# Rescheduling the interleaving of attention steps, expert-tile slots, layernorm statistics and top-k routing across the five engines

A Trainium2 kernel in raw Bass, reviewed for correctness before it was run.

## The reference

~~~python
import numpy as np
import jax
import jax.numpy as jnp
def _softmax(x, axis=-1):
    return jax.nn.softmax(x, axis=axis)
def _gelu(x):
    return jax.nn.gelu(x, approximate=True)
def _silu(x):
    return jax.nn.silu(x)
def _sigmoid(x):
    return jax.nn.sigmoid(x)
def _layernorm(x, axis=-1, eps=1e-05):
    m = jnp.mean(x, axis=axis, keepdims=True)
    v = jnp.var(x, axis=axis, keepdims=True)
    return (x - m) / jnp.sqrt(v + eps)
def _scatter_add(tgt, idx, src, axis=0):
    return tgt.at[idx].add(src)
def _segment_sum(src, seg, n):
    return jax.ops.segment_sum(src, seg, n)
kernel_name = 'mk_adaln_ffn_d1_seqx_r4_560e10'
def setup_inputs(seed: int=0):
    np.random.seed(seed)
    _w = jnp.asarray
    def _rec_inputs():
        import jax
        import jax.numpy as jnp
        _rk = jax.random.key(seed)
        x = 0.5 + 0.2887 * jax.random.normal(jax.random.fold_in(_rk, 1), (16, 256, 256), jnp.float32)
        _lenS = 256 - jax.random.randint(jax.random.fold_in(_rk, 7), (16,), 0, max(1, 256 // 4) + 1, jnp.int32)
        _lenS2 = 256 - jax.random.randint(jax.random.fold_in(_rk, 8), (16,), 0, max(1, 256 // 4) + 1, jnp.int32)
        condB_zX = jax.random.uniform(jax.random.fold_in(_rk, 11), (16,), jnp.float32, 0.0, 0.983423)
        condB_zY = jax.random.uniform(jax.random.fold_in(_rk, 12), (16,), jnp.float32, 0.0, 0.979075)
        condB_zR = jax.random.uniform(jax.random.fold_in(_rk, 13), (16,), jnp.float32, 0.0, 0.9968)
        return (x, condB_zX, condB_zY, condB_zR)
    x, condB_zX, condB_zY, condB_zR = _rec_inputs()
    def _L0_cond_setup():
        import jax, jax.numpy as jnp
        import numpy as np
        key = jax.random.key(seed)
        k1, k2, k3, k4 = jax.random.split(key, 4)
        B, H, W = (64, 256, 256)
        return {'y': jax.random.uniform(k1, (B, H, W), dtype=jnp.float32), 'zX': jax.random.uniform(k2, (B, 1), dtype=jnp.float32), 'zY': jax.random.uniform(k3, (B, 1), dtype=jnp.float32), 'zR': jax.random.uniform(k4, (B, 1), dtype=jnp.float32), 'dx': 1, 'dy': 1}
    _L0_cond_all = _L0_cond_setup()
    _L0_cond_in = {k: v for k, v in _L0_cond_all.items() if k in ()}
    del _L0_cond_all
    def _L0_ffn_setup():
        import jax, jax.numpy as jnp
        import numpy as np
        S, B, H = (512, 1, 256)
        N_HEADS = 16
        HEAD_DIM = H // N_HEADS
        E, K, F = (8, 2, 512)
        EPS = 1e-05
        def layernorm(x, w, b):
            mu = jnp.mean(x, axis=-1, keepdims=True)
            var = jnp.mean(jnp.square(x - mu), axis=-1, keepdims=True)
            return (x - mu) * jax.lax.rsqrt(var + EPS) * w + b
        key = jax.random.key(seed)
        ks = jax.random.split(key, 8)
        std = 0.02
        return {'x': jax.random.normal(ks[0], (S, B, H), dtype=jnp.float32), 'ln1_w': jnp.ones((H,), jnp.float32), 'ln1_b': jnp.zeros((H,), jnp.float32), 'in_proj_w': jax.random.normal(ks[1], (3 * H, H), jnp.float32) * std, 'in_proj_b': jnp.zeros((3 * H,), jnp.float32), 'out_proj_w': jax.random.normal(ks[2], (H, H), jnp.float32) * std, 'out_proj_b': jnp.zeros((H,), jnp.float32), 'ln2_w': jnp.ones((H,), jnp.float32), 'ln2_b': jnp.zeros((H,), jnp.float32), 'router_w': jax.random.normal(ks[3], (E, H), jnp.float32) * std, 'w1': jax.random.normal(ks[4], (E, H, F), jnp.float32) * std, 'w2': jax.random.normal(ks[5], (E, F, H), jnp.float32) * std}
    _L0_ffn_all = _L0_ffn_setup()
    _L0_ffn_in = {k: v for k, v in _L0_ffn_all.items() if k in ('ln1_w', 'ln1_b', 'in_proj_w', 'in_proj_b', 'out_proj_w', 'out_proj_b', 'ln2_w', 'ln2_b', 'router_w', 'w1', 'w2')}
    del _L0_ffn_all
    return {'x': x, 'condB_zX': condB_zX, 'condB_zY': condB_zY, 'condB_zR': condB_zR, 'L0_ffn_ln1_w': _L0_ffn_in['ln1_w'], 'L0_ffn_ln1_b': _L0_ffn_in['ln1_b'], 'L0_ffn_in_proj_w': _L0_ffn_in['in_proj_w'], 'L0_ffn_in_proj_b': _L0_ffn_in['in_proj_b'], 'L0_ffn_out_proj_w': _L0_ffn_in['out_proj_w'], 'L0_ffn_out_proj_b': _L0_ffn_in['out_proj_b'], 'L0_ffn_ln2_w': _L0_ffn_in['ln2_w'], 'L0_ffn_ln2_b': _L0_ffn_in['ln2_b'], 'L0_ffn_router_w': _L0_ffn_in['router_w'], 'L0_ffn_w1': _L0_ffn_in['w1'], 'L0_ffn_w2': _L0_ffn_in['w2']}
def reference(x, condB_zX, condB_zY, condB_zR, L0_ffn_ln1_w, L0_ffn_ln1_b, L0_ffn_in_proj_w, L0_ffn_in_proj_b, L0_ffn_out_proj_w, L0_ffn_out_proj_b, L0_ffn_ln2_w, L0_ffn_ln2_b, L0_ffn_router_w, L0_ffn_w1, L0_ffn_w2):
    import jax
    import jax.numpy as jnp
    def _L0_cond_ref(y, zX, zY, zR, dx, dy):
        import jax, jax.numpy as jnp
        import numpy as np
        yp_x = jnp.pad(y, ((0, 0), (0, 0), (1, 1)), mode='reflect')
        lap_x = (yp_x[:, :, :-2] - 2.0 * y + yp_x[:, :, 2:]) / (dx * dx)
        yp_y = jnp.pad(y, ((0, 0), (1, 1), (0, 0)), mode='reflect')
        lap_y = (yp_y[:, :-2, :] - 2.0 * y + yp_y[:, 2:, :]) / (dy * dy)
        du_dt = zX[:, :, None] * lap_x + zY[:, :, None] * lap_y + zR[:, :, None] * y * (1.0 - y)
        return du_dt
    def _L0_ffn_ref(x, ln1_w, ln1_b, in_proj_w, in_proj_b, out_proj_w, out_proj_b, ln2_w, ln2_b, router_w, w1, w2):
        import jax, jax.numpy as jnp
        import numpy as np
        S, B, H = (512, 1, 256)
        N_HEADS = 16
        HEAD_DIM = H // N_HEADS
        E, K, F = (8, 2, 512)
        EPS = 1e-05
        def layernorm(x, w, b):
            mu = jnp.mean(x, axis=-1, keepdims=True)
            var = jnp.mean(jnp.square(x - mu), axis=-1, keepdims=True)
            return (x - mu) * jax.lax.rsqrt(var + EPS) * w + b
        s, b, h = x.shape
        hn = layernorm(x, ln1_w, ln1_b)
        qkv = hn @ in_proj_w.T + in_proj_b
        q, k, v = jnp.split(qkv, 3, axis=-1)
        q = q.reshape(s, b, N_HEADS, HEAD_DIM)
        k = k.reshape(s, b, N_HEADS, HEAD_DIM)
        v = v.reshape(s, b, N_HEADS, HEAD_DIM)
        scores = jnp.einsum('sbnd,tbnd->bnst', q, k) / np.sqrt(HEAD_DIM)
        causal = jnp.tril(jnp.ones((s, s), bool))
        scores = jnp.where(causal[None, None], scores, -jnp.inf)
        probs = jax.nn.softmax(scores, axis=-1)
        attn = jnp.einsum('bnst,tbnd->sbnd', probs, v).reshape(s, b, h)
        attn = attn @ out_proj_w.T + out_proj_b
        x1 = x + attn
        hn2 = layernorm(x1, ln2_w, ln2_b).reshape(s * b, h)
        logits = hn2 @ router_w.T
        rp = jax.nn.softmax(logits, axis=-1)
        topw, topi = jax.lax.top_k(rp, K)
        gates = jnp.sum(jax.nn.one_hot(topi, E, dtype=hn2.dtype) * topw[..., None], axis=1)
        hmid = jax.nn.gelu(jnp.einsum('th,ehf->tef', hn2, w1), approximate=False)
        y = jnp.einsum('tef,efh->th', hmid * gates[:, :, None], w2)
        return x1 + y.reshape(s, b, h)
    x = x + _L0_ffn_ref(_L0_cond_ref(x, condB_zX[:, None], condB_zY[:, None], condB_zR[:, None], 1, 1), L0_ffn_ln1_w, L0_ffn_ln1_b, L0_ffn_in_proj_w, L0_ffn_in_proj_b, L0_ffn_out_proj_w, L0_ffn_out_proj_b, L0_ffn_ln2_w, L0_ffn_ln2_b, L0_ffn_router_w, L0_ffn_w1, L0_ffn_w2)
    return x
_drawn_inputs = setup_inputs
def setup_inputs(seed=0):
    import zlib
    import numpy as np
    out = dict(_drawn_inputs(seed))
    spreads = {'L0_ffn_ln1_w': (1.0, 0.6),
     'L0_ffn_ln1_b': (0.0, 0.559),
     'L0_ffn_in_proj_b': (0.0, 0.1),
     'L0_ffn_out_proj_b': (0.0, 0.1),
     'L0_ffn_ln2_w': (1.0, 0.6),
     'L0_ffn_ln2_b': (0.0, 0.8)}
    factors = {}
    for name, (base, spread) in spreads.items():
        noise = np.random.default_rng([zlib.crc32(name.encode()), seed]).standard_normal(out[name].shape)
        drawn = base * np.exp(spread * noise) if base else spread * noise
        out[name] = jnp.asarray(drawn.astype(out[name].dtype))
    for name, factor in factors.items():
        out[name] = (out[name] * factor).astype(out[name].dtype)
    return out
~~~

## The kernel before

This version passed the check below.

Parts that the change does not touch are left out, as marked.

~~~python
from contextlib import ExitStack
import concourse.bass as bass
from concourse import mybir
P = 128
F32 = mybir.dt.float32
F32R = mybir.dt.float32r
BF16 = mybir.dt.bfloat16
I32 = mybir.dt.int32
U32 = mybir.dt.uint32
ALU = mybir.AluOpType
ACT = mybir.ActivationFunctionType
AX = mybir.AxisListType.X
EPS = 1e-5
def adaln_moe_block(nc, x, zX, zY, zR, ln1_w, ln1_b, in_w, in_b, out_w, out_b, ln2_w, ln2_b,
                    router_w, w1, w2, out):
    S, B, H = x.shape
    NH, D = 16, H // 16
    E, _, F = w1.shape
    HC, FC = H // P, F // P
    G = B // P * S
    ENDS = (12, 24, G)
    GROUPS = [range(a, b) for a, b in zip((0,) + ENDS, ENDS)]
    NG = len(GROUPS)
    GMAX = max(len(r) for r in GROUPS)
    NTILES = [2 * len(r) + E - 1 for r in GROUPS]
    FIRST = [sum(NTILES[:r]) for r in range(NG + 1)]
    ALL = FIRST[NG]
    SCALE = float(D) ** -0.5
    DU = 5
    TP = 4
    NPV = 3
    ctx = ExitStack()
    with ctx:
        def sb(name, shape, dt=F32):
            return ctx.enter_context(nc.sbuf_tensor(name, shape, dt))
        def psum(name):
            return ctx.enter_context(nc.psum_tensor(name, [P, 512], F32))
        def sem(name):
            return ctx.enter_context(nc.semaphore(name))
        def pair(name):
            return [sem(f"{name}{i}") for i in range(2)]
        hn2_d = nc.dram_tensor("hn2_d", [P, G, H], F32).ap()
        x1_d = nc.dram_tensor("x1_d", [P, G, H], F32).ap()
        xs_d = nc.dram_tensor("xs_d", [ALL * P, H], F32).ap()
        ys_d = nc.dram_tensor("ys_d", [ALL * P, H], F32).ap()
# ... lines 46 to 109 left out
        NC = 4
# ... lines 111 to 116 left out
        gbuf = kv[:, 0:2 * NC, :].rearrange("p (i k) h -> p i k h", k=2)
        x1buf = kv[:, 8:8 + NC, :]
        xbuf = kv[:, 12:12 + NC, :]
        obuf = kv[:, 16:16 + NC, :]
        NPIECE = [(g % S) // TP + 1 for g in range(G)]
        PIECES = [sum(NPIECE[:g]) for g in range(G + 1)]
        NPLACES = 2 + S // TP
        ROUTE = {GROUPS[r][-1] + 2: r for r in range(NG - 1)}
        SCATTER = {}
        for g, r in ROUTE.items():
            for i, step in enumerate(GROUPS[r]):
                SCATTER[g + 1 + i // NPLACES, i % NPLACES] = step
        PLACES = {0: (), 1: (0,), 2: (0, 2), 3: (0, 1, 3), 4: (0, 1, 3, 4)}
        COUNTS = dict(zip(range(S, G + 2), [2, 2, 2, 2, 2, 2, 3, 3, 3, 3, 3, 2, 4, 4, 4, 4, 1, 1]))
        SLOTS = {}
        at = -1
        for g, k in COUNTS.items():
            for place in PLACES[k]:
                SLOTS[g, place] = at
                at += 1
        LEFT = range(at, ALL)
        TAIL = LEFT[2]
        COMBINE = FIRST[NG - 1] + 2
        def group_of(j):
            return [r for r in range(NG) if j >= FIRST[r]][-1]
        QKV_EARLY = 6
        ZT = 5
        ZEROS = [(t, min(ZT, FIRST[r + 1] - t), r) for r in range(NG) for t in range(FIRST[r], FIRST[r + 1], ZT)]
        ZERO_FROM = 2
        W2_FROM = 6
        def rows_left(g, n):
            return n - n // 2 if g >= S else n
        LOOPS = (ALL - 2 - (TAIL + 2)) // 2
        def rt(i, n, k=1):
            return qk_prod[:, 0, i * GMAX * E:(i * GMAX + k * n) * E]
        def half_of(g):
            return g // S, g % S
        block = ctx.enter_context(nc.Block())
        @block.sync
        def _(sp):
            def col(a):
                return a.rearrange("(k p) -> p k", p=P)
            for i, a in enumerate((zX, zY, zR)):
                sp.dma_start(z[:, i, :], a.rearrange("(o n) -> o n", o=1).to_broadcast([P, S])).then_inc(s["z_in"], 16)
# ... lines 161 to 180 left out
            for i, a in enumerate((ln1_w, ln1_b, ln2_w, ln2_b)):
                sp.dma_start(ln[:, i, :], col(a), allow_slow_non_contiguous=True).then_inc(s["params_in"], 16)
            sp.dma_start(braw[:, 0:3, :], in_b.rearrange("(o t h) -> o t h", o=1, h=H)).then_inc(s["bias_in"], 16)
            sp.dma_start(braw[:, 3:4, :], out_b.rearrange("(o t h) -> o t h", o=1, h=H)).then_inc(s["bias_in"], 16)
# ... lines 185 to 200 left out
            def rows_back(g):
                i = g % 2
                sp.wait_ge(hn2_stored[i], 16 * (g // 2 + 1))
                if g >= 2:
                    sp.wait_ge(scattered[i], 32 * (g // 2))
                sp.dma_start(rows[:, i, :], hn2_d[:, g, :]).then_inc(rows_in[i], 16)
            def slot(j):
                if j == -1:
                    tile_in(0)
                    tile_in(1)
                if j + 3 < ALL:
                    tile_in(j + 3)
            def place(g, n):
                if (g, n) in SLOTS:
                    slot(SLOTS[g, n])
                if (g, n) in SCATTER:
                    step = SCATTER[g, n]
                    if step == 0:
                        rows_back(0)
                        rows_back(1)
                    rows_back(step + 2)
            for g in range(-3, G + 2):
                if 2 <= g + 4 < G:
                    load(g + 4)
                if 2 <= g + 3 < E:
                    stage_w1(g + 3)
                if 0 <= g - ZERO_FROM < len(ZEROS):
# ... lines 228 to 236 left out
                if g - 2 >= 0:
                    sp.wait_ge(s["xhat2"], g - 1)
                    sp.dma_start(hn2_d[:, g - 2, :], hn[:, 1, g % 2, :]).then_inc(hn2_stored[g % 2], 16)
                place(g, 0)
                if 0 <= g - 1 < G:
                    sp.wait_ge(s["x1_ready"], g)
                    sp.dma_start(x1_d[:, g - 1, :], x1[:, (g - 1) % 2, :]).then_inc(x1_stored[(g - 1) % 2], 16)
                for n in range(1, NPLACES):
                    place(g, n)
            left = list(LEFT)
            while left[0] < TAIL:
                slot(left.pop(0))
            for step in GROUPS[NG - 1]:
                if step + 2 < G:
# ... lines 251 to 279 left out
        def _(pool):
# ... lines 281 to 292 left out
            link(pool.tensor_tensor(alpha[:, 0, :], alpha[:, 0, :], z[:, 2, :], ALU.add))
            pool.tensor_scalar(alpha[:, 1, :], z[:, 2, :], -1.0, None, ALU.mult).then_inc(s["alpha_ready"], 1)
            def later_constants():
                link(pool.memset(ones_b[:, :], 1.0))
# ... lines 297 to 309 left out
            def neighbours(g):
# ... lines 311 to 313 left out
                link(pool.tensor_tensor(xud[:, i, 0, :], xud[:, i, 0, :], xud[:, i, 1, :], ALU.add))
                pool.tensor_tensor(xud[:, i, 1, :], xp[:, i, 0:H], xp[:, i, 2:H + 2], ALU.add).then_inc(s["sums_ready"], 1)
            def diffuse(g):
                i = g % 2
                d = du[:, g % DU, :]
                pool.wait_ge(s["scaled"], 3 * (g + 1))
                link(pool.tensor_tensor(d, d, xp[:, i, 1:H + 1], ALU.mult))
                link(pool.tensor_tensor(d, d, xud[:, i, 0, :], ALU.add))
                pool.tensor_tensor(d, d, xud[:, i, 1, :], ALU.add).then_inc(s["du_ready"], 1)
            def deviation(g, k):
                pool.wait_ge(s[("stats1", "stats2")[k]], g + 1)
                link(pool.tensor_scalar(rstd[:, k:k + 1], mv[:, k, 1:2], EPS, None, ALU.add))
                pool.tensor_tensor(rstd[:, k:k + 1], rstd[:, k:k + 1], rstd[:, 2:3], ALU.pow).then_inc(s[("rstd1", "rstd2")[k]], 1)
            def scatter(g):
# ... lines 328 to 332 left out
                for k in range(2):
                    pool.indirect_dma_start(xs_d, bass.IndirectOffsetOnAxis(ap=slot_row[:, k, g:g + 1], axis=0),
                                            rows[:, g % 2, :], None).then_inc(scattered[g % 2], 16)
            def gather(g):
                i = g % NC
                if g >= NC:
                    pool.wait_ge(s["out_ready"], g - NC + 1)
                for k in range(2):
                    pool.indirect_dma_start(gbuf[:, i, k, :], None, ys_d[0:FIRST[[r for r in range(NG) if g in GROUPS[r]][0] + 1] * P, :],
                                            bass.IndirectOffsetOnAxis(ap=slot_row[:, k, g:g + 1], axis=0)).then_inc(gathered[i], 16)
            def low(j):
                pool.wait_ge(s["xT_hi_sb"], j + 1)
                pool.tensor_tensor(xT_lo[:, :, :].rearrange("p k b -> p (k b)"), xT[:, :],
                                   xT_hi[:, :, :].rearrange("p k b -> p (k b)").bitcast(F32), ALU.subtract).then_inc(s["xT_lo_sb"], 1)
            def slot(j):
                if j == -1:
                    low(0)
                if j + 2 < ALL:
                    low(j + 2)
            def place(g, n):
                if (g, n) in SLOTS:
                    slot(SLOTS[g, n])
                if (g, n) in SCATTER:
                    scatter(SCATTER[g, n])
            for g in range(-3, G + 2):
                if 0 <= g + 2 < G:
                    deviation(g + 2, 0)
                if g + 3 < G:
                    neighbours(g + 3)
                place(g, 0)
                if 0 <= g - 1 < G:
                    deviation(g - 1, 1)
                place(g, 1)
                place(g, 2)
                if g + 3 < G:
                    diffuse(g + 3)
                if g == -3:
                    later_constants()
                if 0 <= g + 1 < E:
                    w1_low(g + 1)
                for n in range(3, NPLACES):
                    place(g, n)
            for j in LEFT:
                if j < TAIL:
                    slot(j)
            for g in GROUPS[NG - 1]:
                scatter(g)
            pool.wait_ge(s["pv_piece"], PIECES[G])
            for g in range(G):
                if g in (GROUPS[0][0], GROUPS[NG - 1][0]):
                    n = FIRST[NG - 1] if g == 0 else ALL
                    pool.wait_ge(y_out[0], 16 * ((n + 1) // 2))
                    pool.wait_ge(y_out[1], 16 * (n // 2))
                gather(g)
        @block.scalar
        def _(act):
            def flat(t):
                return t[:, :, :].rearrange("p k b -> p (k b)")
            def scale(g):
                i, p = g % 2, g % S
                if g == 0:
                    act.wait_ge(s["alpha_ready"], 1)
                if g >= DU:
                    act.wait_ge(s["x1_ready"], g - DU + 1)
                act.wait_ge(x_in[i], 64 * (g // 2 + 1))
                act.activation(du[:, g % DU, :], xp[:, i, 1:H + 1], ACT.Identity, bias=alpha[:, 0, p:p + 1],
                               scale=alpha[:, 1, p:p + 1]).then_inc(s["scaled"], 1)
                act.wait_ge(s["sums_ready"], g + 1)
# ... lines 401 to 438 left out
            def result(j):
# ... lines 440 to 442 left out
                act.activation(y[:, j % 2, :], b_y[:, 0:H], ACT.Copy).then_inc(s["y_sb"], 1)
            def slot(j):
                if j == -1:
                    turned_in(0)
                else:
                    turned_h(j)
                if 0 <= j - 1 < TAIL:
                    result(j - 1)
                if j + 1 < ALL:
                    gelu(j + 1)
                if j >= 1:
                    store(j - 1, (j - 1) % 2)
                if j + 2 < ALL:
                    turned_in(j + 2)
                if j == ALL - 1:
                    store(j, j % 2)
            def place(g, n):
                if (g, n) in SLOTS:
                    slot(SLOTS[g, n])
            def queries_keys_values(g):
                p = g % S
                act.wait_ge(s["qkv_ready"], g + 1)
                act.activation(q[:, g % 2, :], b_qk[:, 0:H], ACT.Copy).then_inc(s["qkv_sb"], 1)
                if p == 8:
                    act.wait_ge(s["w1_lo_ready"], E)
                if p == 0 and g > 0:
                    act.wait_ge(s["sc_ready"], g)
                act.activation(kv[:, p, :], b_qk[:, H:2 * H], ACT.Copy).then_inc(s["qkv_sb"], 1)
                if p == 0 and g > 0:
                    act.wait_ge(s["pv_piece"], PIECES[g])
                act.activation(kv[:, S + p, :], b_v[:, 0:H], ACT.Copy).then_inc(s["qkv_sb"], 1)
# ... lines 474 to 478 left out
            for g in range(-3, G + 2):
# ... lines 480 to 489 left out
                if g == -3:
                    scale(0)
                    setup()
                early = g >= 0 and QKV_EARLY <= g % S < S - 1
                if early:
                    queries_keys_values(g + 1)
                place(g, 0)
                if 0 <= g < G:
                    n = NH * (g % S + 1)
                    act.wait_ge(s["sc_ready"], g + 1)
                    act.activation(pr[:, 0:n], sc[:, 0:n], ACT.Exp, scale=SCALE).then_inc(s["exp_ready"], 1)
                if 0 < g + 3 < G:
                    scale(g + 3)
                if 0 <= g + 1 < G and not early:
                    queries_keys_values(g + 1)
                if 0 <= g + 2 < E:
                    w1_high(g + 2)
                place(g, 1)
                if 0 <= g + 2 < G:
                    act.wait_ge(s["hT_ready"], g + 3)
                    if g == -2:
                        act.wait_ge(s["params_in"], 16 * 4)
                    if g + 2 >= 1:
                        act.wait_ge(s["qkv_ready"], g + 2)
                    affine(flat(hT), b_tr, 0).then_inc(s["hT_sb"], 1)
                if g - 2 >= 0:
                    act.wait_ge(s["lg_ready"], g - 1)
                    act.activation(logits[:, g - 2, :], b_tr[:, H:H + E], ACT.Copy).then_inc(s["lg_sb"], 1)
                for n in range(2, NPLACES):
                    place(g, n)
                if g in ROUTE:
                    odds(ROUTE[g])
            for j in LEFT[:1]:
                slot(j)
            odds(NG - 1)
            for j in range(LEFT[1], TAIL + 2):
                slot(j)
            with act.Fori(0, LOOPS) as n:
                for i in range(2):
# ... lines 529 to 533 left out
            for j in range(TAIL + 2 + 2 * LOOPS, ALL):
                slot(j)
        @block.vector
        def _(dve):
            count = [0]
            def tick(ins):
                count[0] += 1
                ins.then_inc(s["dve_chain"], 1)
                return count[0]
            def need(n):
                dve.wait_ge(s["dve_chain"], n)
            def link(ins):
                need(tick(ins))
            def spread(col, n, m):
                return col.rearrange("p (n o) -> p n o", o=1).to_broadcast([P, n, m])
            dve.wait_ge(s["bias_split"], 1)
            dve.tensor_tensor(blo, braw.rearrange("o a h -> o (a h)"), bias[0:1, :].bitcast(F32),
# ... lines 551 to 563 left out
            def result(j):
                dve.wait_ge(s["y_ready"], j + 1)
                dve.wait_ge(y_out[j % 2], 16 * (j // 2))
                dve.tensor_copy(y[:, j % 2, :], b_y[:, 0:H]).then_inc(s["y_sb"], 1)
            def slot(j):
                if j + 2 < ALL:
                    low(j + 2)
                result(j)
            def top(g):
                dve.wait_ge(s["lg_sb"], g + 1)
                n = tick(dve.max(top8[:, g, :], logits[:, g, :]))
                return n, g
            def top_index(n_g):
                n, g = n_g
                need(n)
                return tick(dve.max_index(idx8[:, g, :], top8[:, g, :], logits[:, g, :]))
            def route(r, last):
# ... lines 581 to 593 left out
                dve.tensor_tensor(chosen[:, 0:n * E].rearrange("p (g e) -> p g e", e=E), oh[:, 0], oh[:, 1],
                                  ALU.add).then_inc(s["rt_m"], 1)
                dve.wait_ge(s["rt_cum"], r + 1)
                dve.tensor_copy(both, b_tr[:, 0:2 * n * E]).then_inc(s["rt_cum_sb"], 1)
# ... lines 598 to 610 left out
                link(dve.tensor_tensor(dst, dst, cum, ALU.add))
                link(dve.tensor_tensor_scan(endt, ones, nt, 0.0, ALU.mult, ALU.add))
                tiles = NTILES[r]
                tt = qk_prod[:, 1, 0:tiles * E].rearrange("p (t e) -> p t e", e=E)
                te = qk_prod[:, 1, tiles * E:tiles * (E + 1)]
                last = tick(dve.tensor_tensor(first, endt, nt, ALU.subtract))
                made = tick(dve.tensor_tensor(tt, spread(iota_t[:, 0:tiles], tiles, E),
                                              endt.rearrange("p (o e) -> p o e", o=1).to_broadcast([P, tiles, E]), ALU.is_ge))
                need(last)
                last = tick(dve.tensor_scalar(first, first, float(P), float(FIRST[r] * P), ALU.mult, ALU.add))
                need(made)
                made = tick(dve.tensor_reduce(te, tt, AX, ALU.add))
                need(last)
                last = tick(dve.tensor_tensor(dst, dst, first.rearrange("p (o e) -> p o e", o=1).to_broadcast([P, n, E]), ALU.add))
                need(made)
                made = tick(dve.tensor_scalar(te, te, float(E - 1), None, ALU.min))
                need(last)
                for k in range(2):
                    last = tick(dve.tensor_tensor(oh[:, k], oh[:, k], dst, ALU.mult))
                need(made)
                dve.tensor_copy(tab[:, FIRST[r]:FIRST[r + 1]], te)
                need(last)
                link(dve.tensor_reduce(idxf[:, :, 0:n], oh, AX, ALU.add))
                dve.tensor_copy(slot_row[:, :, g0:g1], idxf[:, :, 0:n]).then_inc(s["slots_ready"], 1)
                lg, most = logits[:, g0:g1, :], top8[:, g0:g1, 0:1]
                A = rt(0, n).rearrange("p (g e) -> p g e", e=E)
                g2 = rt(1, n)[:, 0:2 * n].rearrange("p (g k) -> p g k", k=2)
                col = rt(5, n)[:, 0:n]
                dve.wait_ge(s["slots_ready"], r + 1)
                dve.tensor_tensor(g2, top8[:, g0:g1, 0:2], most.to_broadcast([P, n, 2]), ALU.subtract)
                dve.tensor_tensor(A, lg, most.to_broadcast([P, n, E]), ALU.subtract).then_inc(s["rt_sub"], 1)
                dve.wait_ge(s["rt_exp"], r + 1)
                link(dve.tensor_reduce(col, A, AX, ALU.add))
                link(dve.reciprocal(col, col))
                link(dve.tensor_tensor(gates[:, g0:g1, :], g2, spread(col, n, 2), ALU.mult))
            for g in range(-3, G + 2):
                T = g % S + 1
                if 0 <= g + 2 < G:
                    d = du[:, (g + 2) % DU, :]
                    dve.wait_ge(s["du_ready"], g + 3)
                    st = tick(dve.bn_stats(small[:, 48:54], d))
                aggregated = False
                def aggregate():
                    need(st)
                    if g + 2 >= 1:
                        dve.wait_ge(s["xhat1"], g + 2)
                    dve.bn_aggr(mv[:, 0, :], small[:, 48:54]).then_inc(s["stats1"], 1)
                if 0 <= g < G:
                    scv = sc[:, 0:NH * T].rearrange("p (n t) -> p n t", t=T)
                    dve.wait_ge(s["qkv_sb"], 3 * (g + 1))
                    if g >= 1:
                        dve.wait_ge(s["exp_ready"], g)
                    made, summed = [], []
                    def multiply(m):
                        t0, t1 = m * TP, min(T, m * TP + TP)
                        if m >= 2:
                            need(summed[m - 2])
                        made.append(tick(dve.tensor_tensor(
                            qk_prod[:, m % 2, 0:(t1 - t0) * H].rearrange("p (t h) -> p t h", h=H),
                            q[:, g % 2, :].rearrange("p (o h) -> p o h", o=1).to_broadcast([P, t1 - t0, H]),
                            kv[:, t0:t1, :], ALU.mult)))
                    def add_up(m):
                        t0, t1 = m * TP, min(T, m * TP + TP)
                        need(made[m])
                        summed.append(tick(dve.tensor_reduce(
                            scv.rearrange("p n t -> p t n")[:, t0:t1, :],
                            qk_prod[:, m % 2, 0:(t1 - t0) * H].rearrange("p (t n d) -> p t n d", n=NH, d=D), AX, ALU.add)))
                    for m in range(NPIECE[g]):
                        multiply(m)
                        if m == 0 and g + 2 < G:
                            aggregate()
                            aggregated = True
                        if m >= 1:
                            add_up(m - 1)
                    add_up(NPIECE[g] - 1)
                if 0 <= g + 2 < G and not aggregated:
                    aggregate()
                if 0 <= g < G:
                    need(summed[-1])
                    most = tick(dve.tensor_reduce(small[:, 0:NH], scv, AX, ALU.max))
                if 0 <= g - 1 < G:
                    dve.wait_ge(s["o_ready"], g)
                    if g - 1 >= 2:
                        dve.wait_ge(x1_stored[(g - 1) % 2], 16 * ((g - 1) // 2))
                    dve.tensor_tensor(x1[:, (g - 1) % 2, :], du[:, (g - 1) % DU, :], b_at[:, H:2 * H], ALU.add).then_inc(s["x1_ready"], 1)
                if 0 <= g < G:
                    need(most)
                    dve.tensor_tensor(scv, scv, spread(small[:, 0:NH], NH, T), ALU.subtract).then_inc(s["sc_ready"], 1)
                if 0 <= g - 1 < G:
                    dve.wait_ge(s["x1_ready"], g)
                    link(dve.bn_stats(small[:, 54:60], x1[:, (g - 1) % 2, :]))
                    if g - 1 >= 1:
                        dve.wait_ge(s["xhat2"], g - 1)
                    dve.bn_aggr(mv[:, 1, :], small[:, 54:60]).then_inc(s["stats2"], 1)
                if 0 <= g + 2 < G:
                    unit(du[:, (g + 2) % DU, :], g + 2, 0)
                if 0 <= g < G:
                    dve.wait_ge(s["exp_ready"], g + 1)
                    prv = pr[:, 0:NH * T].rearrange("p (n t) -> p n t", t=T)
                    link(dve.tensor_reduce(small[:, 16:16 + NH], prv, AX, ALU.add))
                    link(dve.reciprocal(small[:, 32:32 + NH], small[:, 16:16 + NH]))
                    link(dve.tensor_tensor(prv, prv, spread(small[:, 32:32 + NH], NH, T), ALU.mult))
                    def value_products(m):
                        t0, t1 = m * TP, min(T, m * TP + TP)
                        at = PIECES[g] + m
                        if at >= NPV:
                            dve.wait_ge(s["pv_used"], at - NPV + 1)
                        ins = dve.tensor_tensor(pv_prod[:, at % NPV, 0:(t1 - t0) * H].rearrange("p (t n d) -> p t n d", n=NH, d=D),
                                                kv[:, S + t0:S + t1, :].rearrange("p t (n d) -> p t n d", d=D),
                                                pr[:, 0:NH * T].rearrange("p (n t o) -> p t n o", t=T, o=1)[:, t0:t1, :, :].to_broadcast([P, t1 - t0, NH, D]),
                                                ALU.mult)
                        if rows_left(g, t1 - t0) == t1 - t0:
                            ins.then_inc(s["pv_piece"], 1)
                            return None
                        return tick(ins)
                    def add_pairs(m, done):
                        n = min(TP, T - m * TP)
                        keep = rows_left(g, n)
                        v = pv_prod[:, (PIECES[g] + m) % NPV, :]
                        need(done)
                        dve.tensor_tensor(v[:, 0:(n - keep) * H], v[:, 0:(n - keep) * H], v[:, keep * H:n * H],
                                          ALU.add).then_inc(s["pv_piece"], 1)
                    last = value_products(0)
                    for m in range(1, NPIECE[g]):
                        if T - m * TP == 1 and last is not None:
                            add_pairs(m - 1, last)
                            last = None
                        this = value_products(m)
                        if last is not None:
                            add_pairs(m - 1, last)
                        last = this
                    if last is not None:
                        add_pairs(NPIECE[g] - 1, last)
                if 0 <= g - 1 < G:
                    unit(x1[:, (g - 1) % 2, :], g - 1, 1)
                if 0 <= g - 2 < G:
                    last = top_index(top(g - 2))
                if g in ROUTE:
                    if ROUTE[g] == 0:
                        dve.wait_ge(s["const_ready"], 4)
                    route(ROUTE[g], last)
            route(NG - 1, last)
            def combine(g):
                i = g % NC
                dve.wait_ge(base_in[i], 32 * (g // NC + 1))
                link(dve.tensor_tensor(x1buf[:, i, :], x1buf[:, i, :], xbuf[:, i, :], ALU.add))
                dve.wait_ge(gathered[i], 32 * (g // NC + 1))
                link(dve.scalar_tensor_tensor(out=x1buf[:, i, :], in0=gbuf[:, i, 0, :], scalar=gates[:, g, 0:1],
                                              in1=x1buf[:, i, :], op0=ALU.mult, op1=ALU.add))
                if g >= NC:
                    dve.wait_ge(stored[i], 16 * (g // NC))
                dve.scalar_tensor_tensor(out=obuf[:, i, :], in0=gbuf[:, i, 1, :], scalar=gates[:, g, 1:2],
                                         in1=x1buf[:, i, :], op0=ALU.mult, op1=ALU.add).then_inc(s["out_ready"], 1)
            left = list(range(TAIL, ALL))
            while left[0] < COMBINE:
                slot(left.pop(0))
            for g in range(G):
                if g < GROUPS[NG - 1][0]:
                    while left and left[0] <= COMBINE + g:
                        slot(left.pop(0))
                else:
                    while left:
                        slot(left.pop(0))
                combine(g)
        @block.tensor
        def _(pe):
# ... lines 777 to 808 left out
            def down(j, e):
                pe.wait_ge(s["hmT_sb"], j + 1)
                if not (isinstance(j, int) and j == 0):
                    pe.wait_ge(s["y_sb"], j)
                for k in range(FC):
# ... lines 814 to 816 left out
            def next_expert(j):
                if j in FIRST:
                    pe.wait_ge(s["slots_ready"], group_of(j) + 1)
                return expert(j)
            def slot(j):
                if j == -1:
                    pe.wait_ge(s["w1_lo_ready"], E)
# ... lines 824 to 833 left out
                if j + 2 < ALL:
                    turn_in(j + 2, (j + 2) % 2, (j + 2) // 2 + 1)
                if j >= 0:
                    down(j, e)
            def router(g):
                pe.wait_ge(s["h2T_sb"], g + 1)
                if g + 4 < G:
                    pe.wait_ge(s["hT_sb"], g + 5)
                for k in range(HC):
                    mm = pe.matmul(b_tr[:, H:H + E], h2T[:, k, :], wr[:, k * E:(k + 1) * E], start=(k == 0), stop=(k == HC - 1))
                mm.then_inc(s["lg_ready"], 1)
            def place(g, n):
                if (g, n) in SLOTS:
                    slot(SLOTS[g, n])
            def count_tokens(r):
                n = len(GROUPS[r])
                pe.wait_ge(s["rt_m"], r + 1)
                pe.matmul(b_tr[:, 0:n * E], lower[:, :], chosen[:, 0:n * E], start=True, stop=True)
                pe.matmul(b_tr[:, n * E:2 * n * E], ones_b[:, :], chosen[:, 0:n * E], start=True, stop=True).then_inc(s["rt_cum"], 1)
                pe.wait_ge(s["rt_cum_sb"], r + 1)
            for g in range(-2, G + 2):
                if g - 2 >= 0:
                    pe.wait_ge(s["xhat2"], g - 1)
                    if g - 2 >= 1:
                        pe.wait_ge(s["lg_sb"], g - 2)
                    else:
                        pe.wait_ge(s["hT_sb"], g + 2)
                    for k in range(HC):
                        mm = pe.transpose(b_tr[:, k * P:(k + 1) * P], hn[:, 1, g % 2, k * P:(k + 1) * P], ident[:, :])
                    mm.then_inc(s["h2T_ready"], 1)
                if 0 <= g - 1 < G:
                    pe.wait_ge(s["aT_sb"], g)
                    pe.matmul(b_at[:, H:2 * H], ones_r[:, :], bias[:, 3 * H:4 * H], start=True, stop=False)
                    for k in range(HC):
                        mm = pe.matmul(b_at[:, H:2 * H], aT[:, k, :], wo[:, k, :], start=False, stop=(k == HC - 1))
                    mm.then_inc(s["o_ready"], 1)
                if 0 <= g + 1 < G:
                    if g == -1:
                        pe.wait_ge(s["const_ready"], 3)
                        pe.wait_ge(s["wT_sb"], 6)
                        pe.wait_ge(s["wr_sb"], 1)
                        pe.wait_ge(s["bias_lo_in"], 16)
                    pe.wait_ge(s["hT_sb"], g + 2)
                    if g >= 0:
                        pe.wait_ge(s["qkv_sb"], 3 * (g + 1))
                    for bank, a, b in ((b_qk, 0, 2 * H), (b_v, 2 * H, 3 * H)):
                        pe.matmul(bank[:, 0:b - a], ones_r[:, :], bias[:, a:b], start=True, stop=False)
                        for k in range(HC):
                            mm = pe.matmul(bank[:, 0:b - a], hT[:, k, :], wqkv[:, k, a:b], start=False, stop=(k == HC - 1))
                    mm.then_inc(s["qkv_ready"], 1)
                place(g, 0)
                place(g, 1)
                if 0 <= g + 2 < G:
                    pe.wait_ge(s["xhat1"], g + 3)
                    if g - 2 >= 0:
                        pe.wait_ge(s["h2T_sb"], g - 1)
                    elif g + 2 >= 1:
                        pe.wait_ge(s["hT_sb"], g + 2)
                    for k in range(HC):
                        mm = pe.transpose(b_tr[:, k * P:(k + 1) * P], hn[:, 0, g % 2, k * P:(k + 1) * P], ident[:, :])
                    mm.then_inc(s["hT_ready"], 1)
                if 0 <= g < G:
                    T = g % S + 1
                    if g >= 1:
                        pe.wait_ge(s["x1_ready"], g)
                    for m in range(NPIECE[g]):
                        at = PIECES[g] + m
                        n = rows_left(g, min(TP, T - m * TP))
                        pe.wait_ge(s["pv_piece"], at + 1)
                        for t in range(n):
                            for k in range(HC):
                                lo = t * H + k * P
                                mm = pe.matmul(b_at[:, k * P:(k + 1) * P], pv_prod[:, at % NPV, lo:lo + P], ident[:, :],
                                               start=(m == 0 and t == 0 and k == 0), stop=(m == NPIECE[g] - 1 and t == n - 1),
                                               skip_group_check=True)
                        mm.then_inc(s["pv_used"], 1)
                        if m == 0 and g - 2 >= 0:
                            router(g - 2)
                        place(g, 2 + m)
                if g - 2 >= 0 and g >= G:
                    router(g - 2)
                if g in ROUTE:
                    count_tokens(ROUTE[g])
            slot(LEFT[0])
            count_tokens(NG - 1)
            for j in range(LEFT[1], TAIL + 2):
                slot(j)
            with pe.Fori(0, LOOPS) as n:
                for i in range(2):
# ... lines 923 to 929 left out
            for j in range(TAIL + 2 + 2 * LOOPS, ALL):
                slot(j)
_INS = ["x", "condB_zX", "condB_zY", "condB_zR", "L0_ffn_ln1_w", "L0_ffn_ln1_b", "L0_ffn_in_proj_w",
        "L0_ffn_in_proj_b", "L0_ffn_out_proj_w", "L0_ffn_out_proj_b", "L0_ffn_ln2_w", "L0_ffn_ln2_b",
        "L0_ffn_router_w", "L0_ffn_w1", "L0_ffn_w2"]
def kernel(**inputs):
# ... lines 936 to 940 left out
    for name in _INS:
        a = np.ascontiguousarray(inputs[name])
        arrays[f"in_{name}_dram"] = a
        args.append(nc.dram_tensor(f"in_{name}_dram", a.shape, mybir.dt.from_np(a.dtype), kind="ExternalInput").ap())
    out = nc.dram_tensor("out_dram", inputs["x"].shape, F32, kind="ExternalOutput").ap()
# ... lines 946 to 949 left out
~~~

## The change

The change reorders work inside the per-step pipeline so that engines wait less on each other. Expert slots move to earlier places, and a place may hold several slots. `diffuse` and the `hT` transpose and affine run ahead of the slot in place 1. On the Vector engine, `bn_stats` and `bn_aggr` are hidden between score pieces. The router's `max` and `max_index` move into the next step's softmax chain, where they fill gaps between dependent instructions. The groups' last steps keep a direct call because routing follows at once.

~~~diff
--- before.py
+++ after.py
@@ -125,15 +125,15 @@
         SCATTER = {}
         for g, r in ROUTE.items():
             for i, step in enumerate(GROUPS[r]):
                 SCATTER[g + 1 + i // NPLACES, i % NPLACES] = step
-        PLACES = {0: (), 1: (0,), 2: (0, 2), 3: (0, 1, 3), 4: (0, 1, 3, 4)}
+        PLACES = {0: (), 1: (0,), 2: (0, 1), 3: (0, 1, 2), 4: (0, 0, 1, 2)}
         COUNTS = dict(zip(range(S, G + 2), [2, 2, 2, 2, 2, 2, 3, 3, 3, 3, 3, 2, 4, 4, 4, 4, 1, 1]))
-        SLOTS = {}
+        SLOTS = {(g, n): [] for g in range(-3, G + 2) for n in range(NPLACES)}
         at = -1
         for g, k in COUNTS.items():
-            for place in PLACES[k]:
-                SLOTS[g, place] = at
+            for n in PLACES[k]:
+                SLOTS[g, n].append(at)
                 at += 1
         LEFT = range(at, ALL)
         TAIL = LEFT[2]
         COMBINE = FIRST[NG - 1] + 2
@@ -210,10 +210,10 @@
                     tile_in(1)
                 if j + 3 < ALL:
                     tile_in(j + 3)
             def place(g, n):
-                if (g, n) in SLOTS:
-                    slot(SLOTS[g, n])
+                for j in SLOTS[g, n]:
+                    slot(j)
                 if (g, n) in SCATTER:
                     step = SCATTER[g, n]
                     if step == 0:
                         rows_back(0)
@@ -349,10 +349,10 @@
                     low(0)
                 if j + 2 < ALL:
                     low(j + 2)
             def place(g, n):
-                if (g, n) in SLOTS:
-                    slot(SLOTS[g, n])
+                for j in SLOTS[g, n]:
+                    slot(j)
                 if (g, n) in SCATTER:
                     scatter(SCATTER[g, n])
             for g in range(-3, G + 2):
                 if 0 <= g + 2 < G:
@@ -361,12 +361,12 @@
                     neighbours(g + 3)
                 place(g, 0)
                 if 0 <= g - 1 < G:
                     deviation(g - 1, 1)
+                if g + 3 < G:
+                    diffuse(g + 3)
                 place(g, 1)
                 place(g, 2)
-                if g + 3 < G:
-                    diffuse(g + 3)
                 if g == -3:
                     later_constants()
                 if 0 <= g + 1 < E:
                     w1_low(g + 1)
@@ -456,10 +456,10 @@
                     turned_in(j + 2)
                 if j == ALL - 1:
                     store(j, j % 2)
             def place(g, n):
-                if (g, n) in SLOTS:
-                    slot(SLOTS[g, n])
+                for j in SLOTS[g, n]:
+                    slot(j)
             def queries_keys_values(g):
                 p = g % S
                 act.wait_ge(s["qkv_ready"], g + 1)
                 act.activation(q[:, g % 2, :], b_qk[:, 0:H], ACT.Copy).then_inc(s["qkv_sb"], 1)
@@ -503,16 +503,16 @@
                 if 0 <= g + 1 < G and not early:
                     queries_keys_values(g + 1)
                 if 0 <= g + 2 < E:
                     w1_high(g + 2)
-                place(g, 1)
                 if 0 <= g + 2 < G:
                     act.wait_ge(s["hT_ready"], g + 3)
                     if g == -2:
                         act.wait_ge(s["params_in"], 16 * 4)
                     if g + 2 >= 1:
                         act.wait_ge(s["qkv_ready"], g + 2)
                     affine(flat(hT), b_tr, 0).then_inc(s["hT_sb"], 1)
+                place(g, 1)
                 if g - 2 >= 0:
                     act.wait_ge(s["lg_ready"], g - 1)
                     act.activation(logits[:, g - 2, :], b_tr[:, H:H + E], ACT.Copy).then_inc(s["lg_sb"], 1)
                 for n in range(2, NPLACES):
@@ -644,14 +644,13 @@
                 link(dve.reciprocal(col, col))
                 link(dve.tensor_tensor(gates[:, g0:g1, :], g2, spread(col, n, 2), ALU.mult))
             for g in range(-3, G + 2):
                 T = g % S + 1
-                if 0 <= g + 2 < G:
-                    d = du[:, (g + 2) % DU, :]
+                aggregated = False
+                def stats():
                     dve.wait_ge(s["du_ready"], g + 3)
-                    st = tick(dve.bn_stats(small[:, 48:54], d))
-                aggregated = False
-                def aggregate():
+                    return tick(dve.bn_stats(small[:, 48:54], du[:, (g + 2) % DU, :]))
+                def aggregate(st):
                     need(st)
                     if g + 2 >= 1:
                         dve.wait_ge(s["xhat1"], g + 2)
                     dve.bn_aggr(mv[:, 0, :], small[:, 48:54]).then_inc(s["stats1"], 1)
@@ -677,15 +676,17 @@
                             qk_prod[:, m % 2, 0:(t1 - t0) * H].rearrange("p (t n d) -> p t n d", n=NH, d=D), AX, ALU.add)))
                     for m in range(NPIECE[g]):
                         multiply(m)
                         if m == 0 and g + 2 < G:
-                            aggregate()
-                            aggregated = True
+                            st = stats()
                         if m >= 1:
                             add_up(m - 1)
+                        if m == 1 and g + 2 < G:
+                            aggregate(st)
+                            aggregated = True
                     add_up(NPIECE[g] - 1)
                 if 0 <= g + 2 < G and not aggregated:
-                    aggregate()
+                    aggregate(st if g >= 0 else stats())
                 if 0 <= g < G:
                     need(summed[-1])
                     most = tick(dve.tensor_reduce(small[:, 0:NH], scv, AX, ALU.max))
                 if 0 <= g - 1 < G:
@@ -706,10 +707,15 @@
                     unit(du[:, (g + 2) % DU, :], g + 2, 0)
                 if 0 <= g < G:
                     dve.wait_ge(s["exp_ready"], g + 1)
                     prv = pr[:, 0:NH * T].rearrange("p (n t) -> p n t", t=T)
-                    link(dve.tensor_reduce(small[:, 16:16 + NH], prv, AX, ALU.add))
-                    link(dve.reciprocal(small[:, 32:32 + NH], small[:, 16:16 + NH]))
+                    total = tick(dve.tensor_reduce(small[:, 16:16 + NH], prv, AX, ALU.add))
+                    ordered = top(g - 3) if 0 <= g - 3 and g - 1 not in ROUTE else None
+                    need(total)
+                    total = tick(dve.reciprocal(small[:, 32:32 + NH], small[:, 16:16 + NH]))
+                    if ordered:
+                        top_index(ordered)
+                    need(total)
                     link(dve.tensor_tensor(prv, prv, spread(small[:, 32:32 + NH], NH, T), ALU.mult))
                     def value_products(m):
                         t0, t1 = m * TP, min(T, m * TP + TP)
                         at = PIECES[g] + m
@@ -742,9 +748,9 @@
                     if last is not None:
                         add_pairs(NPIECE[g] - 1, last)
                 if 0 <= g - 1 < G:
                     unit(x1[:, (g - 1) % 2, :], g - 1, 1)
-                if 0 <= g - 2 < G:
+                if g in ROUTE or g >= G:
                     last = top_index(top(g - 2))
                 if g in ROUTE:
                     if ROUTE[g] == 0:
                         dve.wait_ge(s["const_ready"], 4)
@@ -842,10 +848,10 @@
                 for k in range(HC):
                     mm = pe.matmul(b_tr[:, H:H + E], h2T[:, k, :], wr[:, k * E:(k + 1) * E], start=(k == 0), stop=(k == HC - 1))
                 mm.then_inc(s["lg_ready"], 1)
             def place(g, n):
-                if (g, n) in SLOTS:
-                    slot(SLOTS[g, n])
+                for j in SLOTS[g, n]:
+                    slot(j)
             def count_tokens(r):
                 n = len(GROUPS[r])
                 pe.wait_ge(s["rt_m"], r + 1)
                 pe.matmul(b_tr[:, 0:n * E], lower[:, :], chosen[:, 0:n * E], start=True, stop=True)
@@ -881,9 +887,8 @@
                         for k in range(HC):
                             mm = pe.matmul(bank[:, 0:b - a], hT[:, k, :], wqkv[:, k, a:b], start=False, stop=(k == HC - 1))
                     mm.then_inc(s["qkv_ready"], 1)
                 place(g, 0)
-                place(g, 1)
                 if 0 <= g + 2 < G:
                     pe.wait_ge(s["xhat1"], g + 3)
                     if g - 2 >= 0:
                         pe.wait_ge(s["h2T_sb"], g - 1)
@@ -891,8 +896,9 @@
                         pe.wait_ge(s["hT_sb"], g + 2)
                     for k in range(HC):
                         mm = pe.transpose(b_tr[:, k * P:(k + 1) * P], hn[:, 0, g % 2, k * P:(k + 1) * P], ident[:, :])
                     mm.then_inc(s["hT_ready"], 1)
+                place(g, 1)
                 if 0 <= g < G:
                     T = g % S + 1
                     if g >= 1:
                         pe.wait_ge(s["x1_ready"], g)
~~~

## The check

The check is the build for the chip, then a run in the instruction-level simulator with its race detector on. The run must end, and the outputs must be finite and agree with the reference within bounds. The ways it can end:

A. it passes
B. a data race: two accesses to the same memory (SBUF, PSUM or DRAM) that nothing orders, a PSUM bank conflict among them
C. a semaphore race: a wait that different increments can meet, or an increment or clear that is not ordered with a wait and can change what the wait sees
D. deadlock or hang: instructions wait on each other for ever, whether the build finds the cycle, the simulator stops, or the run times out
E. NaN or inf turns up in an output or on the way
F. wrong values: finite, but they differ from the reference by more than the check allows
G. a read of memory that was never written or still holds another tile's data, or an access out of bounds
H. the build refuses the kernel: no space, an operand or instruction that the hardware rules do not allow, or a check of the builder such as low-precision accumulation
I. the chip stops the program with an error

## The review, before the run

Sizes: S=16, B=256, so G=32. `GROUPS` are 0–11, 12–23 and 24–31; `FIRST`=[0,31,62,85]; `ROUTE`={13:0, 25:1}.

**Slot table.** `COUNTS` sums to 47, so slots −1..45 are placed, `LEFT` starts at 46, `TAIL`=48 and `LOOPS`=16, all as before. Every (g, n) now has a list, and each engine walks it in the same order. The highest place used is 2. PE reaches it through `place(g, 2 + m)` with m=0, so even a one-piece step has it. Steps 32 and 33 use place 0 only. Two slots in place 0 at g=28..31 run back to back, as the tail already does. Safe.

**Order around place 1.** PE and ACT both move it behind the `hT` work. ACT's affine needs `hT_ready` g+3, which PE now issues before its place 1. Pool's `diffuse(g+3)` needs `scaled`, which ACT issues before its place 1. The exp before that scale needs `sc_ready`, which depends on PE's output projection ahead of place 0. PE's router wait on `hT_sb` is met by the affine ahead of ACT's place 1. No cycle found.

**Scatter places.** `(14..15, n)` and `(26..27, n)` are unchanged. SP's `rows_back` waits on Pool scatters whose predecessors are met.

**Statistics.** `stats()` waits `du_ready` g+3, from Pool's previous iteration. `aggregate(st)` has `need(st)`. One-piece steps fall through to `aggregate(st if g >= 0 else stats())`. `small[:, 48:54]` is rewritten only after the `rstd1` round trip of the previous step. Safe.

**Softmax chain.** The reduce, `max`, reciprocal and `max_index` each tick `dve_chain` once. `need(total)` and the `need(n)` inside `top_index` cover every true dependency. `top(g-3)` waits `lg_sb` g−2, written in ACT's previous iteration. Safe.

**Top-k coverage, the place that deserves the least trust.** Formerly every g with `0 <= g - 2 < G` handled step g−2, covering 0..31. Now there are two sources:
- `ordered = top(g - 3) if 0 <= g - 3 and g - 1 not in ROUTE` sits inside `if 0 <= g < G`. So g=3..31 gives steps 0..28, skipping g=14 (step 11) and g=26 (step 23).
- `if g in ROUTE or g >= G: last = top_index(top(g - 2))` gives g=13 → 11, g=25 → 23, g=32 → 30 and g=33 → 31.

Step 29 is in neither list. It would need g=32 in the softmax block, which stops at 31, or g=31 in the direct call, which requires g ≥ 32. No line shown writes `top8[:, 29, :]` or `idx8[:, 29, :]` anywhere else.

Step 29 belongs to the last group, so `route(NG - 1, last)` reads both. `need(last)` is satisfied by step 31, so nothing stalls. The integer index fill probably matches no expert, which leaves `oh` zero and `slot_row` 0. The float side is worse: `dve.tensor_tensor(g2, top8[:, g0:g1, 0:2], most.to_broadcast([P, n, 2]), ALU.subtract)` takes the never-written row, which the simulator holds as NaN. The second subtract, into `A`, does the same. The exp, the sum, the reciprocal and `gates[:, 29, :]` follow, then `combine(29)` and the output rows of step 29.

Steps 0–28 and both earlier routes are sound, so the run should reach this point. The subtraction comes right after `slots_ready`, before the scatter of step 29 could send all 128 partitions to one row. The doubt is whether the report names a NaN or an unwritten read. Since unwritten memory is modelled as NaN, the NaN is likelier.

A 0.05, B 0.04, C 0.02, D 0.05, E 0.57, F 0.04, G 0.21, H 0.01, I 0.01

Forecast: E.

## The result

The version read memory that it had not written, or went out of bounds.

~~~text
RuntimeError: Attempt to read data for sbuf tensor idx8 (id: 42) accessed memory that's partially uninitialized
~~~

## The repair

A later version passed the same check. Against the failing version:

~~~diff
--- before.py
+++ after.py
@@ -743,20 +743,20 @@
                             last = None
                         this = value_products(m)
                         if last is not None:
                             add_pairs(m - 1, last)
                         last = this
                     if last is not None:
                         add_pairs(NPIECE[g] - 1, last)
                 if 0 <= g - 1 < G:
                     unit(x1[:, (g - 1) % 2, :], g - 1, 1)
-                if g in ROUTE or g >= G:
-                    last = top_index(top(g - 2))
+                for step in ([g - 3, g - 2] if g == G else [g - 2] if g in ROUTE or g > G else []):
+                    last = top_index(top(step))
                 if g in ROUTE:
                     if ROUTE[g] == 0:
                         dve.wait_ge(s["const_ready"], 4)
                     route(ROUTE[g], last)
             route(NG - 1, last)
             def combine(g):
                 i = g % NC
                 dve.wait_ge(base_in[i], 32 * (g // NC + 1))
                 link(dve.tensor_tensor(x1buf[:, i, :], x1buf[:, i, :], xbuf[:, i, :], ALU.add))
~~~

## Why

**The fault.** The change moves most of the router's top-k from two steps behind the loop to three steps behind it, but the direct calls at the loop's end do not cover every step that this leaves over.

Before, `if 0 <= g - 2 < G:` handled step g−2 on every trip. The loop is `for g in range(-3, G + 2)`, so with G = 2 · 16 = 32 trips 2 to 33 covered steps 0 to 31.

After, two lines share the work.

- `ordered = top(g - 3) if 0 <= g - 3 and g - 1 not in ROUTE else None` stands under `if 0 <= g < G`. It therefore runs for g = 3 to 31 and reaches steps 0 to 28 at most. `ROUTE` has keys 13 and 25, so it skips g = 14 and g = 26, which would be steps 11 and 23.
- `if g in ROUTE or g >= G:` calls `top_index(top(g - 2))`. This gives step 11 at g = 13, step 23 at g = 25, step 30 at g = 32 and step 31 at g = 33.

The union lacks step 29. At lag three it belongs to trip 32, where the softmax block no longer runs. At lag two it belongs to trip 31, where the direct call does not yet run.

**How the message comes about.** The lines shown write `idx8[:, g, :]` only in `top_index`, and `top8[:, g, :]` only in `top`. Rows 0 to 11 and 12 to 23 are complete when their groups are routed, so `route(0, …)` and `route(1, …)` find what they need.

The last group holds steps 24 to 31. `route(NG - 1, last)` runs after the loop with seven of those eight rows written. That agrees with the tool's word: "sbuf tensor idx8 (id: 42) accessed memory that's partially uninitialized".

Nothing made the routing wait for step 29. `last` comes from step 31, so the semaphore waits were satisfied.

The visible lines of `route` use `oh`, the per-expert selection, before they subtract `top8` values into `g2`. A read of `idx8` that feeds `oh` would come ahead of that subtraction, which would explain why the tool named `idx8`. The reading instruction is not among the lines printed.

**The repair.** The guard becomes a loop header, and the call takes `step`: `for step in ([g - 3, g - 2] if g == G else [g - 2] if g in ROUTE or g > G else []):`. Trip 32 now handles steps 29 and 30, and trip 33 handles step 31. Trips 13 and 25 still handle steps 11 and 23. Every step from 0 to 31 is now covered exactly once.

This cures the fault, since the missing indices and top values are now computed. It does not hide it by filling the buffer. `top(29)` at trip 32 waits `lg_sb` 30, as every call of `top` waits for its own logits. Both new instructions tick `dve_chain` before step 31's index does, so reaching `last` implies that they finished too.

The repaired version keeps the new slot places, the moved `diffuse`, the moved `hT` work and the delayed `stats`, and it passed. None of those caused this failure.

**Not settled.** The report does not name the instruction, the row or the trip. Row 29 follows from the count above. What values a run past this read would have produced is not run.

## On a chip

By the code, yes: step 29 would be routed and weighted from whatever `idx8` and `top8` held at row 29, so its rows would most likely go to wrong experts with wrong gates, and its scatter could land on other tokens' rows. This rests on the kernel's code; it was not run on a chip, and nothing shown says that the chip would report the read.

## The review in hindsight

The review named the cause exactly: it counted both lists, found that "Step 29 is in neither list", and named `idx8[:, 29, :]` as unwritten. It then chose E, where the result was G, to which it gave 0.21.

The step that went wrong is "The integer index fill probably matches no expert, which leaves `oh` zero and `slot_row` 0." It let the read of the unwritten index pass without objection and carried the run on to the subtraction of `top8`. "Since unwritten memory is modelled as NaN, the NaN is likelier" then decided the letter.

The review's own chain put the index ahead of the float values: `oh` and `slot_row` are made before `g2`. By that chain the first consumer of row 29 was a read of never-written indices. The review itself took the index for an integer, in which a NaN would not show, so an unwritten-read report was the better guess for that first read. The exact reading line is left out above and could not be checked.

## What to carry to other kernels

When work in a software pipeline moves to a larger lag, list the steps that each call site covers, trip by trip, and check that their union is the whole range; the last trips are where one fell out here. Look at the guard that encloses the new call site, since here `if 0 <= g < G` cut the delayed work off before its final trip. A wait on the last item's tick does not show that every earlier item was issued. To predict the symptom, find the first instruction that consumes the missing data and ask what a checker would say of that read.
